# Transformer layer: two attention blocks, then routed and shared experts

A Trainium2 kernel in raw Bass, and a series of changes to it. Each change is traced through the code, then its result is given.

The kernel runs 16 tiles of 128 tokens through a three-stage software pipeline: stage a is causal attention, stage b is latent attention with a look-back window, and stage c is the router, the shared expert and the scatter of token rows into per-expert slots in DRAM. One `step` per engine works on tile `a`, `b` and `c` at once, and TensorE passes results through eight PSUM banks, four for stage a (`SA`), three for stage b (`SB`) and one for stage c (`SC`). Afterwards `run_experts` takes 16 experts through a ring of four SBUF buffers, with transposes, gate and up products, down products and an accumulating scatter into `y_dram`. Within these loops a hand-over is a semaphore count per tile or per expert, and `at` skips a wait whose threshold is the integer 0 or less.

## The inputs

The reference program's inputs, by name, type and shape:

~~~text
x: float32 [16, 128, 256]
ctx_2048: float32 [16, 128, 256]
itok_BxS_0_1023: int32 [16, 128]
L0_attn_W_qkv: float32 [768, 256]
L0_attn_W_o: float32 [256, 256]
L0_xattn_W_kvc: float32 [256, 64]
L0_xattn_W_dq: float32 [256, 96]
L0_xattn_W_uq: float32 [96, 2048]
L0_xattn_W_qr: float32 [96, 1024]
L0_xattn_W_uk: float32 [64, 2048]
L0_xattn_W_kr: float32 [64, 64]
L0_xattn_W_uv: float32 [64, 2048]
L0_xattn_W_o: float32 [2048, 256]
L0_ffn_gate_w: float32 [16, 256]
L0_ffn_w_gate: float32 [16, 256, 176]
L0_ffn_w_up: float32 [16, 256, 176]
L0_ffn_w_down: float32 [16, 176, 256]
L0_ffn_sw_gate: float32 [256, 352]
L0_ffn_sw_up: float32 [256, 352]
L0_ffn_sw_down: float32 [352, 256]
~~~

## The kernel

This version passes the check below. Parts that the changes do not touch are left out, as marked.

~~~python
from contextlib import ExitStack
import numpy as np
import concourse.bass as bass
from concourse import mybir
ALU = mybir.AluOpType
ACT = mybir.ActivationFunctionType
AX = mybir.AxisListType
F32 = mybir.dt.float32
BF16 = mybir.dt.bfloat16
I32 = mybir.dt.int32
U32 = mybir.dt.uint32
P = 128
TILES, CM = 16, 256
CC = CM // P
H, HD = 16, 16
VW = 32
KVC, QC, R = 64, 96, 64
XHD = 128
LOOKBACK = 8
NEG = -1e30
E, TOPK, EI, CAP = 16, 4, 176, 128
SI = 352
SH = SI // 2
ROWW = CM + E + 1
NTOK = TILES * P
SCALE_A = HD ** -0.5
SCALE_B = float(np.float32(1.0) / np.sqrt(XHD + R).astype(np.float32))
RMS_EPS = 1.1920929e-07
LN_EPS = 1e-5
NOSLOT = 4096
D_RING = 4
def layer(nc, io, y_out):
    ctx = ExitStack()
    with ctx:
        def sb(name, shape, dt=F32):
            return ctx.enter_context(nc.sbuf_tensor(name, shape, dt))
        def sem(name):
            return ctx.enter_context(nc.semaphore(name))
        slots_dram = nc.dram_tensor("slots_dram", (E * CAP, ROWW), F32, kind="Internal").ap()
        y_dram = [nc.dram_tensor(f"y{n}_dram", (NTOK + P, CM), F32, kind="Internal").ap() for n in range(2)]
# ... lines 41 to 138 left out
        sh_midT = sb("sh_midT", [P, 3, P])
        y_sb = sb("y_sb", [P, CM])
        ew = sb("ew", [P, D_RING, CC, 2 * EI])
        ewd = sb("ewd", [EI // 2, D_RING, 2, CM])
        ex = sb("ex", [P, D_RING, ROWW])
        etok = sb("etok", [P, D_RING], U32)
        exT = sb("exT", [P, 2, CC, P])
        e_exp = sb("e_exp", [P, 2, EI])
        e_act = sb("e_act", [P, 2, EI])
        e_mid = sb("e_mid", [P, 2, EI])
        e_midT = sb("e_midT", [EI // 2, 2, 2, P])
        e_out = sb("e_out", [P, 2, CM])
        uqT = score_b[:, 0:12, :].rearrange("p a b -> p (a b)").rearrange("p (h q) -> p h q", q=QC)
        ukT = prob_b[:, 0:8, :].rearrange("p a b -> p (a b)").rearrange("p (h q) -> p h q", q=KVC)
        uvT = prob_b[:, 8:16, :].rearrange("p a b -> p (a b)").rearrange("p (h q) -> p h q", q=KVC)
        wox_lo = prob_bT[:, :, :].rearrange("p a b -> p (a b)").rearrange("p (h o) -> p h o", o=CM)
        wox_hi = [q[:, :, :].rearrange("p a b -> p (a b)").rearrange("p (h o) -> p h o", o=CM) for q in (qq_e, qq_o)]
# ... lines 156 to 165 left out
        bank = [ctx.enter_context(nc.psum_tensor(f"bank{i}", [P, 512], F32)) for i in range(8)]
        SA, SB, SC = bank[0:4], bank[4:7], bank[7]
# ... lines 168 to 247 left out
        c_midT_psum = sem("c_midT_psum")
        c_midT = sem("c_midT")
        c_down = sem("c_down")
        c_y = sem("c_y")
        y_out_s = sem("y_out_s")
        ew_in = [sem(f"ew_in{i}") for i in range(D_RING)]
        ex_in = [sem(f"ex_in{i}") for i in range(D_RING)]
        d_xT_psum, d_xT = sem("d_xT_psum"), sem("d_xT")
        d_gu_psum, d_exp, d_mid = sem("d_gu_psum"), sem("d_exp"), sem("d_mid")
        d_midT_psum, d_midT = sem("d_midT_psum"), sem("d_midT")
        d_down, d_out = sem("d_down"), sem("d_out")
        d_added = [sem("d_added0"), sem("d_added1")]
        yl_in = [sem(f"yl_in{g}") for g in range(4)]
        e_var, e_rstd, e_done, final_out = sem("e_var"), sem("e_rstd"), sem("e_done"), sem("final_out")
        def at(eng, s, value):
            if not isinstance(value, int) or value > 0:
                eng.wait_ge(s, value)
        def link(eng, s, base):
            n = [0]
            def f(ins):
                n[0] += 1
                ins.then_inc(s, 1)
                eng.wait_ge(s, base + n[0])
            return f
        def two_ago(e, i, back):
            if isinstance(i, int):
                return e - 1
            return e - 1 if back <= 2 else e
        def alone(eng):
            eng.sem_inc(waited, 1)
        def earlier_pairs(i, k):
            return 2 * i + (k - 3) // 2
        def run_steps(step, eng):
            step(0, None, None)
            step(1, 0, None)
            step(2, 1, 0)
            with eng.Fori(3, TILES) as i:
                step(i, i - 1, i - 2)
            step(None, TILES - 1, TILES - 2)
            step(None, None, TILES - 1)
        def run_experts(step, eng):
            for k in range(D_RING):
                step(0, k)
            with eng.Fori(1, E // D_RING) as i:
                for k in range(D_RING):
                    step(i, k)
            for k in range(3):
                step(E // D_RING, k)
        def have(i, k, n):
            if isinstance(i, int):
                return 0 <= D_RING * i + k - n < E
            return True
        block = ctx.enter_context(nc.Block())
        @block.sync
        def _(eng):
# ... lines 303 to 306 left out
            def load(dst, name, s):
                eng.dma_start(dst[:, :, :], io[name].rearrange(chunked, p=P)).then_inc(s, 16)
            load_xT(0)
            load(wqkv, "wqkvT", wqkv_in)
            eng.dma_start(uqT, io["uqT"].rearrange("(h d) q -> d h q", d=XHD)).then_inc(wqk_in, 16)
            eng.dma_start(ukT, io["ukT"].rearrange("(h d) q -> d h q", d=XHD)).then_inc(wqk_in, 16)
            load(wkvc2, "wkvc2", wlate_in)
            load(wdq, "wdq", wlate_in)
            eng.dma_start(wkr2[:, :, :], io["wkr2"].rearrange("p (a n) -> p a n", a=2)).then_inc(wlate_in, 16)
            eng.dma_start(wqr[:, :, :], io["wqr"].rearrange("p (a n) -> p a n", a=2)).then_inc(wlate_in, 16)
            eng.dma_start(uvT, io["uvT"].rearrange("(h d) q -> d h q", d=XHD)).then_inc(wvo_in, 16)
            xo = io["wox"].rearrange("(h d) o -> d h o", d=XHD)
            eng.dma_start(wox_lo, xo[:, 0:8, :]).then_inc(wvo_in, 16)
# ... lines 320 to 323 left out
            load(wsh, "wsh", wlate_in)
            eng.dma_start(wshd[:, 0:2, :], io["wshd"][0:2 * P, :].rearrange(chunked, p=P)).then_inc(wlate_in, 16)
            eng.dma_start(wshd[0:SI - 2 * P, 2, :], io["wshd"][2 * P:SI, :]).then_inc(wlate_in, 16)
            eng.wait_ge(pool_zeros, 1)
            eng.dma_start(empty_row[:, ROWW - 1:ROWW].bitcast(I32), io["empty_no"]).then_inc(empty_in, 16)
            eng.wait_ge(empty_in, 16)
            for e in range(E):
                eng.dma_start(slots_dram[e * CAP:(e + 1) * CAP, :], empty_row).then_inc(zeros_out, 16)
            for y in y_dram:
                eng.dma_start(y[NTOK:NTOK + P, :], empty_row[:, 0:CM]).then_inc(zeros_out, 16)
            def load_expert(i, k):
                e = D_RING * i + k
                at(eng, d_gu_psum, e - D_RING + 1 if not isinstance(i, int) or i else 0)
                eng.dma_start(ew[:, k, :, :], io["ew"][bass.ds(e, 1), :, :].rearrange(
                    "e (c p) n -> p (e c) n", p=P)).then_inc(ew_in[k], 16)
                at(eng, d_down, e - D_RING + 1 if not isinstance(i, int) or i else 0)
                eng.dma_start(ewd[:, k, :, :], io["ewd"][bass.ds(e, 1), :, :].rearrange(
                    "e (c p) n -> p (e c) n", c=2)).then_inc(ew_in[k], 16)
            def load_slots(i, k):
                e = D_RING * i + k
                at(eng, d_out, e - D_RING + 1 if not isinstance(i, int) or i else 0)
                eng.dma_start(ex[:, k, :], slots_dram[bass.ds(e * CAP, CAP), :]).then_inc(ex_in[k], 16)
            for k in range(D_RING):
                load_expert(0, k)
            def store_shared(t):
                eng.wait_ge(c_y, t + 1)
                eng.dma_start(y_dram[0][bass.ds(t * P, P), :], row[:, 0:CM]).then_inc(y_out_s, 16)
                eng.dma_start(y_dram[1][bass.ds(t * P, P), :], y_sb[:, :]).then_inc(y_out_s, 16)
            def step(a, b, c):
                if a is not None and not (isinstance(a, int) and a == 0):
# ... lines 354 to 369 left out
            store_shared(TILES - 1)
            eng.wait_ge(c_sent, 16 * TOPK * TILES)
            for k in range(D_RING):
                load_slots(0, k)
            with eng.Fori(1, E // D_RING) as i:
                for k in range(D_RING):
                    load_expert(i, k)
                    load_slots(i, k)
            for n in range(2):
                eng.wait_ge(d_added[n], 16 * E // 2)
            tokens = "(g p j) c -> g p (j c)"
            ov = y_out.rearrange("b s c -> (b s) c").rearrange(tokens, p=P, j=4)
            for g in range(4):
                for n in range(2):
# ... lines 384 to 390 left out
        def _(eng):
# ... lines 392 to 414 left out
            def a_scores(t, g):
# ... lines 416 to 419 left out
                for j in range(4):
                    rows = slice(32 * j, 32 * j + HD)
                    mm = eng.matmul(SA[j][:, P * g:P * g + P], kT[rows, g, :], qT[rows, g, :],
                                    start=True, stop=True)
                mm.then_inc(a_score, 1)
            def a_values(t):
                eng.wait_ge(a_masked, 4 * t + 4)
# ... lines 427 to 448 left out
            def b_input(t):
# ... lines 450 to 456 left out
                for c in range(CC):
                    turn(SB[2][:, P * c:P * c + P], x1[:, P * c:P * c + P])
                for c in range(CC):
                    mm = eng.matmul(SB[2][:, CM:CM + P], wkvc2[:, c, :], ctxT[:, c, :],
                                    start=c == 0, stop=c == CC - 1)
                mm.then_inc(b_in_psum, 1)
            def b_latent(t):
                eng.wait_ge(b_in, t + 1)
                at(eng, b_res, t)
                for c in range(CC):
                    eng.matmul(SB[0][0:QC, 0:P], wdq[:, c, :], x1T[:, c, :], start=c == 0, stop=c == CC - 1)
                for s in range(2):
                    eng.matmul(SB[0][:, P * (1 + s):P * (2 + s)], wkr2[:, s, :], kk_e[0:KVC, :],
                               start=True, stop=True)
                turn(SB[0][:, 3 * P:3 * P + KVC], kk_e[0:KVC, :]).then_inc(b_qc_psum, 1)
            def b_queries(t, half):
                eng.wait_ge(b_qc, t + 1)
                for use, bk in enumerate((SB[1], SB[2], SB[0])):
                    if half == 1:
                        eng.wait_ge(b_rot, 4 * t + 1 + use) if use < 2 else eng.wait_ge(b_nope, 2 * t + 1)
                    elif use == 0:
                        at(eng, b_attT, 2 * t)
                    elif use == 2:
                        eng.wait_ge(b_keys, t + 1)
                    for j in range(4):
                        pair = slice(P * (4 * half + j), P * (4 * half + j) + P)
                        w = wqk[:, pair] if use == 2 else wqr[:, use, pair]
                        mm = eng.matmul(bk[:, P * j:P * j + P], w, qcT[:, :], start=True, stop=True)
                    mm.then_inc(b_q_psum, 1)
            def b_scores(t, g):
                if g % 2 == 0:
# ... lines 488 to 507 left out
            def b_values(t, half):
                eng.wait_ge(b_pT, 4 * t + 2 + 2 * half)
                for odd in range(2):
                    heads = prob_bT[:, 8 * half + odd:8 * half + 8:2, :]
                    mm = eng.matmul(SB[half][KVC * odd:KVC * odd + KVC, :].rearrange("p (j q) -> p j q", q=P),
                                    v_b[:, :], heads, start=True, stop=True)
                mm.then_inc(b_av, 1)
            def b_out(t, half):
                eng.wait_ge(b_attT, 2 * t + half + 1)
                for j in range(4 * half, 4 * half + 4):
                    mm = eng.matmul(SB[0][:, 0:CM], att_bT[:, j, :], wvo[:, j, :],
# ... lines 519 to 644 left out
            def expert(i, k):
                if have(i, k, 0):
                    e = D_RING * i + k
                    eng.wait_ge(ex_in[k], 16 * (i + 1))
                    at(eng, d_xT, two_ago(e, i, 0))
                    for c in range(CC):
                        mm = turn(bank[k % 2][:, P * c:P * c + P], ex[:, k, P * c:P * c + P])
                    mm.then_inc(d_xT_psum, 1)
                if have(i, k, 1):
                    e, s = D_RING * i + k - 1, (k - 1) % D_RING
                    eng.wait_ge(ew_in[s], 16 * 2 * (i + 1 if k >= 1 else i))
                    eng.wait_ge(d_xT, e + 1)
                    at(eng, d_mid, two_ago(e, i, 1 - k))
                    for c in range(CC):
                        mm = eng.matmul(bank[2 + s % 2][:, 0:2 * EI], exT[:, s % 2, c, :], ew[:, s, c, :],
                                        start=c == 0, stop=c == CC - 1)
                    mm.then_inc(d_gu_psum, 1)
                if have(i, k, 2):
                    e, s = D_RING * i + k - 2, (k - 2) % D_RING
                    eng.wait_ge(d_mid, e + 1)
                    at(eng, d_midT, two_ago(e, i, 2 - k))
                    for c in range(2):
                        mm = turn(bank[4 + s % 2][0:EI // 2, P * c:P * c + P],
                                  e_mid[:, s % 2, EI // 2 * c:EI // 2 * (c + 1)])
                    mm.then_inc(d_midT_psum, 1)
                if have(i, k, 3):
                    e, s = D_RING * i + k - 3, (k - 3) % D_RING
                    eng.wait_ge(d_midT, e + 1)
                    at(eng, d_out, two_ago(e, i, 3 - k))
                    for c in range(2):
                        mm = eng.matmul(bank[6 + s % 2][:, 0:CM], e_midT[:, s % 2, c, :], ewd[:, s, c, :],
                                        start=c == 0, stop=c == 1)
                    mm.then_inc(d_down, 1)
            eng.wait_ge(c_y, TILES)
            run_experts(expert, eng)
        @block.scalar
        def _(eng):
            def a_value_copy(t):
                eng.wait_ge(a_qkv, t + 1)
                at(eng, a_av, t)
                eng.activation(v_a[:, :, 0:HD], SA[1][:, 0:CM].rearrange("p (h d) -> p h d", d=HD),
                               ACT.Copy).then_inc(a_v, 1)
            def a_q_copy(t):
                eng.wait_ge(a_tr, 2 * t + 1)
                at(eng, a_score, 4 * t)
                eng.activation(qT[:, :, :], SA[2][:, :].rearrange("p (g q) -> p g q", q=P),
                               ACT.Copy).then_inc(a_qT, 1)
            def a_k_copy(t):
                eng.wait_ge(a_tr, 2 * t + 2)
                at(eng, a_score, 4 * t)
                eng.activation(kT[:, :, :], SA[3][:, :].rearrange("p (g q) -> p g q", q=P),
                               ACT.Copy).then_inc(a_kT, 1)
            def a_raw_copy(t):
                eng.wait_ge(a_av, t + 1)
                at(eng, a_raw_turned, t)
                eng.activation(att_raw[:, :, :], SA[0][:, :].rearrange("p (g q) -> p g q", q=P),
                               ACT.Copy).then_inc(a_raw, 1)
            def a_exps(t):
                eng.wait_ge(a_score, 4 * t + 4)
                at(eng, a_av, t)
                for j in range(4):
                    eng.activation(prob_a[:, 4 * j:4 * j + 4, :], SA[j][:, :].rearrange("p (g q) -> p g q", q=P),
                                   ACT.Exp, scale=SCALE_A).then_inc(a_exp, 1)
            def a_att_copy(t):
                eng.wait_ge(a_attT_psum, t + 1)
                at(eng, a_wo, t)
                eng.activation(att_aT[:, :, :], SA[3][:, 0:CM].rearrange("p (c q) -> p c q", q=P),
                               ACT.Copy).then_inc(a_attT, 1)
            def b_input_copy(t):
                eng.wait_ge(b_in_psum, t + 1)
                at(eng, b_qc_psum, t)
                at(eng, b_score_psum, 4 * t)
                eng.activation(x1T[:, :, :], SB[2][:, 0:CM].rearrange("p (c q) -> p c q", q=P), ACT.Copy)
                eng.activation(kk_e[0:KVC, :], SB[2][0:KVC, CM:CM + P], ACT.Copy)
                eng.activation(kk_o[KVC:2 * KVC, :], SB[2][KVC:2 * KVC, CM:CM + P], ACT.Copy).then_inc(b_in, 1)
            def b_latent_copy(t):
                eng.wait_ge(b_qc_psum, t + 1)
                at(eng, b_q_psum, 6 * t)
                at(eng, b_av, 2 * t)
                eng.activation(qcT[:, :], SB[0][0:QC, 0:P], ACT.Copy)
                eng.activation(v_b[:, :], SB[0][:, 3 * P:3 * P + KVC], ACT.Copy).then_inc(b_qc, 1)
            def b_nope_copy(t, half):
                eng.wait_ge(b_q_psum, 6 * t + 3 * half + 3)
                at(eng, b_score_psum, 4 * t)
                src = SB[0][:, :].rearrange("p (j q) -> p j q", q=P)
                eng.activation(qq_e[0:KVC, 4 * half:4 * half + 4, :], src[0:KVC], ACT.Copy)
                eng.activation(qq_o[KVC:2 * KVC, 4 * half:4 * half + 4, :], src[KVC:2 * KVC],
                               ACT.Copy).then_inc(b_nope, 1)
            def b_exps(t, g):
                eng.wait_ge(b_score, 4 * t + g + 1)
# ... lines 735 to 740 left out
            def b_prob_copy(t, g):
                eng.wait_ge(b_pT_psum, 4 * t + g + 1)
                at(eng, b_av, 2 * t)
                eng.activation(prob_bT[:, 4 * g:4 * g + 4, :], SB[(2 + g) % 3][:, :].rearrange(
                    "p (j q) -> p j q", q=P), ACT.Copy).then_inc(b_pT, 1)
            def b_att_copy(t, half):
                eng.wait_ge(b_av, 2 * t + half + 1)
                at(eng, b_wo, t)
                eng.activation(att_bT[:, 4 * half:4 * half + 4, :], SB[half][:, :].rearrange(
                    "p (j q) -> p j q", q=P), ACT.Copy).then_inc(b_attT, 1)
            def c_input_copy(t):
                eng.wait_ge(b_x2, t + 1)
                at(eng, c_sent, 16 * TOPK * t)
                at(eng, y_out_s, 32 * t)
                eng.activation(row[:, 0:CM], x2[:, :], ACT.Copy).then_inc(c_row, 1)
                eng.wait_ge(c_xT_psum, t + 1)
                at(eng, c_gu_psum, 2 * t)
                eng.activation(x2T[:, :, :], SC[:, 0:CM].rearrange("p (c q) -> p c q", q=P),
                               ACT.Copy).then_inc(c_xT, 1)
            def c_router_exp(t):
                eng.wait_ge(c_logit, t + 1)
                eng.wait_ge(c_top, t + 1)
                eng.activation(gexp[:, :], logit[:, :], ACT.Exp, bias=neg_top[:, :],
                               accum_out=gsum[:, :]).then_inc(c_gexp, 1)
# ... lines 765 to 768 left out
            def c_mid_copy(t):
                eng.wait_ge(c_midT_psum, t + 1)
                at(eng, c_down, t)
                eng.activation(sh_midT[:, 0:2, :], SC[:, 0:2 * P].rearrange("p (c q) -> p c q", q=P), ACT.Copy)
                eng.activation(sh_midT[0:SI - 2 * P, 2, :], SC[0:SI - 2 * P, 2 * P:3 * P],
                               ACT.Copy).then_inc(c_midT, 1)
            def copy_wqk():
                for b in range(2):
                    eng.wait_ge(wqk_psum, b + 1)
                    eng.activation(wqk[:, 512 * b:512 * b + 512], bank[4 + b][0:QC, :], ACT.Copy).then_inc(wqk_sb, 1)
            def copy_wvo():
                for n, b in enumerate((6, 7, 4, 5)):
                    eng.wait_ge(wvo_psum, n + 1)
                    eng.activation(wvo[:, 2 * n:2 * n + 2, :], bank[b][:, :].rearrange("p (j o) -> p j o", o=CM),
                                   ACT.Copy).then_inc(wvo_sb, 1)
            for dst, name in ((cos_a, "cos_a"), (sin_a, "sin_a"), (ident, "ident"), (cos_b, "cos_b"),
                              (sin_b, "sin_b"), (key_pos, "key_pos"), (slot_base, "slot_base"),
                              (expert_no, "expert_no"), (earlier, "earlier")):
                eng.dma_start(dst[:, :], io[name]).then_inc(const_in, 16)
            eng.dma_start(row[:, ROWW - 1:ROWW].bitcast(I32), io["token_no"]).then_inc(const_in, 16)
            eng.wait_ge(dve_setup, 4)
            def step(a, b, c):
                if b is not None:
                    b_input_copy(b)
                if a is not None:
                    a_value_copy(a)
                if b is None and c is None:
                    copy_wqk()
                if b is not None:
                    b_latent_copy(b)
                if c is not None:
                    c_input_copy(c)
                if b is not None:
                    b_nope_copy(b, 0)
                if c is not None:
                    c_router_exp(c)
                if b is not None:
                    b_nope_copy(b, 1)
                    b_exps(b, 0)
# ... lines 808 to 832 left out
                    b_att_copy(b, 1)
                if a is not None:
                    a_att_copy(a)
                if c is not None:
                    c_mid_copy(c)
            run_steps(step, eng)
            def expert(i, k):
                if have(i, k, 0):
                    e = D_RING * i + k
                    eng.wait_ge(d_xT_psum, e + 1)
                    at(eng, d_gu_psum, two_ago(e, i, 0))
                    eng.activation(exT[:, k % 2, :, :], bank[k % 2][:, 0:CM].rearrange("p (c q) -> p c q", q=P),
                                   ACT.Copy).then_inc(d_xT, 1)
                if have(i, k, 1):
                    e, s = D_RING * i + k - 1, (k - 1) % D_RING
                    eng.wait_ge(d_gu_psum, e + 1)
                    at(eng, d_mid, two_ago(e, i, 1 - k))
                    eng.activation(e_exp[:, s % 2, :], bank[2 + s % 2][:, 0:EI], ACT.Tanh, scale=0.5)\
                       .then_inc(d_exp, 1)
                if have(i, k, 2):
                    e, s = D_RING * i + k - 2, (k - 2) % D_RING
                    eng.wait_ge(d_midT_psum, e + 1)
                    at(eng, d_down, two_ago(e, i, 2 - k))
                    eng.activation(e_midT[:, s % 2, :, :], bank[4 + s % 2][0:EI // 2, 0:2 * P].rearrange(
                        "p (c q) -> p c q", q=P), ACT.Copy).then_inc(d_midT, 1)
            run_experts(expert, eng)
        @block.vector
        def _(eng):
# ... lines 861 to 875 left out
            def a_scale(t):
                eng.wait_ge(a_rs, t + 1)
                at(eng, a_tr, 2 * t)
                eng.tensor_tensor(qk_pad[:, :, 0:HD], qk_rot[:, :].rearrange("p (i d) -> p i d", d=HD),
                                  qk_rs[:, :, None].to_broadcast([P, 2 * H, HD]), ALU.mult).then_inc(a_qk, 1)
            def a_normalise(t):
                eng.wait_ge(a_raw_turned, t + 1)
                then = link(eng, chain_a_att, t)
                heads = SA[2][:, :].rearrange("p (h d) -> p h d", d=VW)
                then(eng.reciprocal(rec_a[:, :, None], heads[:, :, HD:HD + 1]))
                at(eng, a_attT_psum, t)
                eng.tensor_tensor(att_a[:, :].rearrange("p (h d) -> p h d", d=HD), heads[:, :, 0:HD],
                                  rec_a[:, :, None].to_broadcast([P, H, HD]), ALU.mult).then_inc(a_att, 1)
            def norm(which, res, out, then, var_s, rstd_s, t, done_s):
                then(eng.bn_stats(stats[which][:, :], res[:, :]))
                alone(eng)
                eng.bn_aggr(mv[which][:, :], stats[which][:, :]).then_inc(var_s, 1)
                eng.wait_ge(rstd_s, t + 1)
                eng.tensor_scalar(out[:, :], res[:, :], mv[which][:, 0:1], rstd[which][:, :],
                                  ALU.subtract, ALU.mult).then_inc(done_s, 1)
            def a_residual(t):
                eng.wait_ge(a_wo, t + 1)
                eng.wait_ge(x_in_s, 16 * (t + 1))
                eng.tensor_tensor(res_a[:, :], SA[1][:, 0:CM], x_in[:, :], ALU.add).then_inc(a_res, 1)
                eng.wait_ge(a_res, t + 1)
                at(eng, b_keep, t)
                at(eng, b_in_psum, t)
                norm("a", res_a, x1, link(eng, chain_a_norm, t), a_var, a_rstd, t, a_x1)
            def b_rotate_keys(t):
                eng.wait_ge(b_qc, t + 1)
                at(eng, b_score_psum, 4 * t)
                then = link(eng, chain_b_latent, t)
                eng.tensor_tensor(kr_cos[:, :], SB[0][:, P:2 * P], cos_b[:, :], ALU.mult)
                then(eng.tensor_tensor(kr_sin[:, :], SB[0][:, 2 * P:3 * P], sin_b[:, :], ALU.mult))
                eng.tensor_tensor(kk_e[R:2 * R, :], kr_cos[R:2 * R, :], kr_sin[R:2 * R, :], ALU.add)
                eng.tensor_tensor(kk_o[0:R, :], kr_cos[0:R, :], kr_sin[0:R, :], ALU.add).then_inc(b_keys, 1)
            def b_rotate(t, half):
                at(eng, b_rope, 4 * t)
                for use, dst, tab, bk in ((0, qr_cos, cos_b, SB[1]), (1, qr_sin, sin_b, SB[2])):
                    eng.wait_ge(b_q_psum, 6 * t + 3 * half + use + 1)
                    eng.tensor_tensor(dst[:, half, :].rearrange("p (j q) -> p j q", q=P),
                                      bk[:, :].rearrange("p (j q) -> p j q", q=P),
                                      tab[:, None, :].to_broadcast([P, 4, P]), ALU.mult).then_inc(b_rot, 1)
            def b_rotate_add(t, half):
                eng.wait_ge(b_rot, 4 * t + 2 * half + 2)
                at(eng, b_score_psum, 4 * t)
                for dst, rows in ((qq_e, slice(R, 2 * R)), (qq_o, slice(0, R))):
                    eng.tensor_tensor(dst[rows, 4 * half:4 * half + 4, :].rearrange("p j q -> p (j q)"),
                                      qr_cos[rows, half, :], qr_sin[rows, half, :], ALU.add).then_inc(b_rope, 1)
            def b_window(t):
                eng.wait_ge(seg_in, 16 * (t + 1))
                at(eng, b_score, 4 * t)
                then = link(eng, chain_b_mask, 3 * t)
                then(eng.tensor_copy(seg_f[:, :], seg[:, :]))
                then(eng.tensor_scalar(mask_d[:, :], key_pos[:, :], seg_f[:, :], None, ALU.subtract))
                then(eng.tensor_scalar(mask_b[:, :], mask_d[:, :], 0.0, NEG, ALU.is_gt, ALU.mult))
                eng.tensor_scalar(mask_d[:, :], mask_d[:, :], -float(LOOKBACK), NEG, ALU.is_lt, ALU.mult)\
                   .then_inc(b_mask, 1)
                eng.wait_ge(b_mask, 2 * t + 1)
                eng.tensor_tensor(mask_b[:, :], mask_b[:, :], mask_d[:, :], ALU.add).then_inc(b_mask, 1)
                eng.wait_ge(b_mask, 2 * t + 2)
            def b_maxima(t, g):
                eng.wait_ge(b_score_psum, 4 * t + g + 1)
                at(eng, b_prob, 4 * t)
                then = link(eng, chain_b_max, 4 * t + g)
                alone(eng)
                for j in range(4):
                    h = 4 * g + j
                    ins = eng.tensor_tensor_reduce(score_b[:, h, :], SB[(1 + g) % 3][:, P * j:P * j + P],
                                                   mask_b[:, :], SCALE_B, -3.0e38, ALU.add, ALU.max,
                                                   max_b[:, h:h + 1])
                then(ins)
                eng.tensor_scalar(negmax_b[:, 4 * g:4 * g + 4], max_b[:, 4 * g:4 * g + 4], -1.0, None,
                                  ALU.mult).then_inc(b_score, 1)
            def b_weigh(t, g):
                eng.wait_ge(b_prob, 4 * t + g + 1)
                heads = slice(4 * g, 4 * g + 4)
                link(eng, chain_b_att, 4 * t + g)(eng.reciprocal(rec_b[:, heads], den_b[:, heads]))
                eng.tensor_tensor(prob_b[:, heads, :], prob_b[:, heads, :],
                                  rec_b[:, heads, None].to_broadcast([P, 4, P]), ALU.mult).then_inc(b_weights, 1)
            def b_residual(t):
                eng.wait_ge(b_wo, t + 1)
                eng.wait_ge(b_keep, t + 1)
                eng.tensor_tensor(res_b[:, :], SB[0][:, 0:CM], x1_keep[:, :], ALU.add).then_inc(b_res, 1)
                eng.wait_ge(b_res, t + 1)
                at(eng, c_row, t)
                at(eng, c_xT_psum, t)
                norm("b", res_b, x2, link(eng, chain_b_norm, t), b_var, b_rstd, t, b_x2)
            def c_logits(t):
                eng.wait_ge(c_logit_psum, t + 1)
                at(eng, c_gexp, t)
                eng.tensor_copy(logit[:, :], SC[:, 0:E]).then_inc(c_logit, 1)
                eng.wait_ge(c_logit, t + 1)
                eng.tensor_reduce(neg_top[:, :], logit[:, :], AX.X, ALU.max, negate=True).then_inc(c_top, 1)
            def c_choose(t):
                eng.wait_ge(c_gexp, t + 1)
                then = link(eng, chain_c_choose, 14 * t)
                then(eng.reciprocal(grec[:, :], gsum[:, :]))
                then(eng.tensor_scalar(gprob[:, :], gexp[:, :], grec[:, :], None, ALU.mult))
                alone(eng)
                then(eng.max(top8[:, :], gprob[:, :]))
                alone(eng)
                then(eng.max_index(top_no[:, :], top8[:, :], gprob[:, :]))
                then(eng.tensor_copy(top_nof[:, :], top_no[:, :]))
                then(eng.tensor_scalar(chosen[:, 0, :], expert_no[:, :], top_nof[:, 0:1], None, ALU.is_equal))
                for k in range(1, TOPK):
                    then(eng.scalar_tensor_tensor(chosen[:, k % 2, :], expert_no[:, :], top_nof[:, k:k + 1],
                                                  chosen[:, (k - 1) % 2, :], ALU.is_equal, ALU.add))
                mask = chosen[:, (TOPK - 1) % 2, :]
                at(eng, c_rank, t)
                eng.tensor_copy(chosen_bf[:, :], mask).then_inc(c_chosen, 1)
                then(eng.tensor_tensor(wsel[:, :], gprob[:, :], mask, ALU.mult))
                then(eng.tensor_reduce(wsum[:, 0:1], wsel[:, :], AX.X, ALU.add))
                then(eng.tensor_scalar(wsum[:, 1:2], wsum[:, 0:1], 1e-20, None, ALU.add))
                then(eng.reciprocal(wrec[:, :], wsum[:, 1:2]))
                at(eng, c_sent, 16 * TOPK * t)
                then(eng.tensor_scalar(row[:, CM:CM + E], wsel[:, :], wrec[:, :], None, ALU.mult))
                eng.tensor_scalar(row[:, ROWW - 1:ROWW].bitcast(I32), row[:, ROWW - 1:ROWW].bitcast(I32),
                                  float(P), None, ALU.add).then_inc(c_row, 1)
            def c_slots(t):
                eng.wait_ge(c_rank, t + 1)
                then = link(eng, chain_c_slot, 3 * t)
                eng.tensor_tensor(slot_u[:, :], slot_base[:, :], SC[:, 0:E], ALU.subtract)
                then(eng.scalar_tensor_tensor(slot_v[:, :], SC[:, 0:E], float(CAP), chosen[:, (TOPK - 1) % 2, :],
                                              ALU.is_lt, ALU.mult))
                eng.tensor_tensor(seen_bf[:, :], seen_bf[:, :], chosen_bf[:, :], ALU.add)
                then(eng.tensor_tensor(slot_s[:, :], slot_u[:, :], slot_v[:, :], ALU.mult))
                alone(eng)
                then(eng.max(slot8[:, :], slot_s[:, :]))
                at(eng, c_sent, 16 * TOPK * t)
                eng.tensor_scalar(slot_no[:, :], slot8[:, :], -1.0, float(NOSLOT), ALU.mult, ALU.add)\
                   .then_inc(c_slot, 1)
            def c_middle(t, half):
                eng.wait_ge(c_gexp2, 2 * t + half + 1)
                then = link(eng, chain_c_mid, 2 * t + half)
                then(eng.scalar_tensor_tensor(sh_act[:, half, :], sh_exp[:, half, :], 1.0, SC[:, 0:SH],
                                              ALU.add, ALU.mult))
                at(eng, c_midT_psum, t)
                eng.scalar_tensor_tensor(sh_mid[:, SH * half:SH * half + SH], sh_act[:, half, :], 0.5,
                                         SC[:, SH:2 * SH], ALU.mult, ALU.mult).then_inc(c_mid, 1)
            def c_result(t):
                eng.wait_ge(c_down, t + 1)
                at(eng, y_out_s, 32 * t)
                eng.tensor_copy(y_sb[:, :], SC[:, 0:CM]).then_inc(c_y, 1)
# ... lines 1020 to 1026 left out
            def step(a, b, c):
                if a is not None:
                    a_rope(a)
                if b is not None:
                    b_rotate_keys(b)
                    b_window(b)
                    b_rotate(b, 0)
                if c is not None:
                    c_logits(c)
                if b is not None:
                    b_rotate_add(b, 0)
                    b_rotate(b, 1)
                    b_maxima(b, 0)
                if a is not None:
                    a_scale(a)
                if b is not None:
                    b_rotate_add(b, 1)
                    b_maxima(b, 1)
                if c is not None:
                    c_middle(c, 0)
                if b is not None:
                    b_weigh(b, 0)
                    b_maxima(b, 2)
                    b_weigh(b, 1)
                    b_maxima(b, 3)
                    b_weigh(b, 2)
                    b_weigh(b, 3)
                if c is not None:
                    c_choose(c)
                    c_middle(c, 1)
                if a is not None:
                    a_normalise(a)
                if c is not None:
                    c_slots(c)
                if a is not None:
                    a_residual(a)
                if b is not None:
                    b_residual(b)
                if c is not None:
                    c_result(c)
            run_steps(step, eng)
            def expert(i, k):
                if have(i, k, 1):
                    e, s = D_RING * i + k - 1, (k - 1) % D_RING
                    b = bank[2 + s % 2]
                    eng.wait_ge(d_exp, e + 1)
                    then = link(eng, chain_d_mid, e)
                    then(eng.scalar_tensor_tensor(e_act[:, s % 2, :], e_exp[:, s % 2, :], 1.0, b[:, 0:EI],
                                                  ALU.add, ALU.mult))
                    at(eng, d_midT_psum, two_ago(e, i, 1 - k))
                    eng.scalar_tensor_tensor(e_mid[:, s % 2, :], e_act[:, s % 2, :], 0.5, b[:, EI:2 * EI],
                                             ALU.mult, ALU.mult).then_inc(d_mid, 1)
                if have(i, k, 3):
                    e, s = D_RING * i + k - 3, (k - 3) % D_RING
                    eng.wait_ge(d_down, e + 1)
                    at(eng, d_added[s % 2], 16 * earlier_pairs(i, k))
                    eng.tensor_copy(etok[:, s:s + 1], ex[:, s, ROWW - 1:ROWW].bitcast(U32))
                    eng.tensor_scalar(e_out[:, s % 2, :], bank[6 + s % 2][:, 0:CM], ex[:, s, bass.ds(e + CM, 1)],
                                      None, ALU.mult).then_inc(d_out, 1)
            run_experts(expert, eng)
            for g in range(4):
                eng.wait_ge(yl_in[g], 32)
                then = link(eng, chain_e_norm, 2 * g)
                fin = fin_in[0][g]
# ... lines 1091 to 1104 left out
        def _(eng):
# ... lines 1106 to 1114 left out
            def b_copy(t):
                eng.wait_ge(a_x1, t + 1)
                at(eng, b_res, t)
                alone(eng)
                eng.tensor_copy(x1_keep[:, :], x1[:, :]).then_inc(b_keep, 1)
            def a_root(t):
                eng.wait_ge(a_ss, t + 1)
                at(eng, a_qk, t)
                root(qk_ss[:, :], qk_ms[:, :], qk_rs[:, :], chain_a_rs, t, a_rs, RMS_EPS, 1.0 / HD)
            def a_causal(t):
                for j in range(4):
                    eng.wait_ge(a_exp, 4 * t + j + 1)
                    alone(eng)
                    pj = prob_a[:, 4 * j:4 * j + 4, :]
                    eng.affine_select(out=pj, in_=pj, compare_op=ALU.is_ge, fill=zero, base=0,
                                      pattern=[[0, 4], [1, P]], channel_multiplier=-1).then_inc(a_masked, 1)
# ... lines 1131 to 1138 left out
            def c_send(t):
                eng.wait_ge(c_slot, t + 1)
                eng.wait_ge(c_row, 2 * t + 2)
                if isinstance(t, int) and t == 0:
                    eng.wait_ge(zeros_out, 16 * (E + 2))
                alone(eng)
                for k in range(TOPK):
                    eng.indirect_dma_start(
                        out=slots_dram[:, :], out_offset=bass.IndirectOffsetOnAxis(ap=slot_no[:, k:k + 1], axis=0),
                        in_=row[:, :], in_offset=None, bounds_check=last_slot, oob_is_err=False)\
                       .then_inc(c_sent, 16)
            zero = eng.to_reg(0.0)
            last_slot, last_row = eng.to_reg(E * CAP - 1), eng.to_reg(NTOK + P - 1)
            eng.memset(ex[:, :, :], 0.0).then_inc(pool_zeros, 1)
            eng.memset(minus_half[:, :], -0.5).then_inc(pool_zeros, 1)
            eng.wait_ge(pool_zeros, 2)
            def step(a, b, c):
                if b is not None:
                    b_copy(b)
                if a is not None:
                    a_root(a)
                    a_causal(a)
                if c is not None:
                    c_send(c)
                if a is not None:
                    a_norm_root(a)
                if b is not None:
                    b_norm_root(b)
            run_steps(step, eng)
            def expert(i, k):
                if have(i, k, 3):
                    e, s = D_RING * i + k - 3, (k - 3) % D_RING
                    eng.wait_ge(d_out, e + 1)
                    at(eng, d_added[s % 2], 16 * earlier_pairs(i, k))
                    alone(eng)
                    eng.indirect_dma_start(
                        out=y_dram[s % 2][:, :],
                        out_offset=bass.IndirectOffsetOnAxis(ap=etok[:, s:s + 1], axis=0),
                        in_=e_out[:, s % 2, :], in_offset=None, bounds_check=last_row, oob_is_err=True,
                        compute_op=ALU.add).then_inc(d_added[s % 2], 16)
            eng.wait_ge(y_out_s, 32 * TILES)
            run_experts(expert, eng)
# ... lines 1181 to 1183 left out
def _tables():
# ... lines 1185 to 1187 left out
    sign_a = np.tile(np.array([-1, 1], np.float32), HD // 2)
    half = R // 2
    inv_b = (1.0 / np.float32(10000.0) ** (np.arange(half, dtype=np.float32) / np.float32(half))).astype(np.float32)
    ang_b = np.tile((pos[:, None] * inv_b[None, :]).T, (4, 1))
    sign_b = np.tile(np.repeat(np.array([-1, 1], np.float32), half), 2)[:, None]
    p = np.arange(P)
    return {
        "ident": np.eye(P, dtype=np.float32),
        "cos_a": np.tile(np.cos(ang_a), (1, 2 * H)).astype(np.float32),
        "sin_a": np.tile(np.sin(ang_a) * sign_a, (1, 2 * H)).astype(np.float32),
        "cos_b": np.cos(ang_b).astype(np.float32),
        "sin_b": (np.sin(ang_b) * sign_b).astype(np.float32),
        "key_pos": np.tile(p.astype(np.float32), (P, 1)),
        "slot_base": np.tile((NOSLOT - CAP * np.arange(E)).astype(np.float32), (P, 1)),
        "expert_no": np.tile(np.arange(E, dtype=np.float32), (P, 1)),
# ... lines 1203 to 1206 left out
def _layouts(i):
    T = np.ascontiguousarray
# ... lines 1209 to 1234 left out
def kernel(**inputs):
# ... lines 1236 to 1239 left out
    for name, a in {**_layouts({k: np.asarray(v) for k, v in inputs.items()}), **_tables()}.items():
        arrays[f"in_{name}"] = a
        io[name] = nc.dram_tensor(f"in_{name}", a.shape, mybir.dt.from_np(a.dtype), kind="ExternalInput").ap()
    y = nc.dram_tensor("out_y", (TILES, P, CM), F32, kind="ExternalOutput").ap()
# ... lines 1244 to 1247 left out
~~~

## The check

Each version is built for the chip and then run in the instruction-level simulator with its race detector on. The run must end, and the outputs must be finite and agree with the reference within bounds. A version can fail by a data race (a PSUM bank conflict among them), a semaphore race, a deadlock, NaN or inf, wrong values, a read of memory that it has not written, or a refusal by the build. The simulator fills memory that was never written with NaN and refuses most reads of bytes that still belong to an earlier tile.

## Change 1, to the kernel above

~~~diff
--- before.py
+++ after.py
@@ -462,7 +462,7 @@
                 mm.then_inc(b_in_psum, 1)
             def b_latent(t):
                 eng.wait_ge(b_in, t + 1)
-                at(eng, b_res, t)
+                at(eng, b_attT, 2 * t)
                 for c in range(CC):
                     eng.matmul(SB[0][0:QC, 0:P], wdq[:, c, :], x1T[:, c, :], start=c == 0, stop=c == CC - 1)
                 for s in range(2):
@@ -902,7 +902,7 @@
                 at(eng, b_in_psum, t)
                 norm("a", res_a, x1, link(eng, chain_a_norm, t), a_var, a_rstd, t, a_x1)
             def b_rotate_keys(t):
-                eng.wait_ge(b_qc, t + 1)
+                eng.wait_ge(b_qc_psum, t + 1)
                 at(eng, b_score_psum, 4 * t)
                 then = link(eng, chain_b_latent, t)
                 eng.tensor_tensor(kr_cos[:, :], SB[0][:, P:2 * P], cos_b[:, :], ALU.mult)
~~~

The change makes `b_latent` wait on `b_attT` at `2 * t` where it waited on `b_res`, and makes `b_rotate_keys` wait on `b_qc_psum` where it waited on `b_qc`. Two things are to be checked: whether `b_residual` of the previous tile has read `SB[0]` before `b_latent` overwrites it, and whether `b_latent_copy` and `b_rotate_keys` never access bank `SB[0]` at the same time.

`b_att_copy` raises `b_attT` twice per tile, so `2 * t` is reached when its half 1 for tile `t - 1` ends. `b_out` for that half waits for this very count before it writes `SB[0]`, and `b_residual` reads the sums after `b_wo`. The new wait is met before the read starts and does not order it. At `t = 0` the wait is skipped, so this fault begins at tile 1.

In `step(1, 0, None)`, `b_latent(0)` raises `b_qc_psum` to 1. ScalarE's `b_latent_copy(0)` then reads `SB[0]` twice, columns 0 to 127 and 384 to 447, and only the second read raises `b_qc`. VectorE's `b_rotate_keys(0)` now waits for the same `b_qc_psum` of 1, and `at(eng, b_score_psum, 4 * t)` is skipped. It reads `SB[0][:, P:2 * P]`.

One increment frees both engines onto `bank[4]`, all partitions. The Trainium skill's page "PSUM — Partial Sum Buffer" states that two engines on one bank and quadrant collide, reads against reads and disjoint columns included. The reads race at tile 0, one step before the first fault.

Verdict: it fails with a data race.

Result: the version failed with a data race.

~~~text
PsumBankConflict: PSUM bank conflict (core 0): DVE READ(bank4) and the earlier Activation READ(bank4) both use PSUM bank 4, partitions 0-31, and nothing orders them: the earlier instruction is Activation instruction #31 and engine DVE is only synchronized with Activation instructions through #28. Two engines may not access one 2048-byte PSUM bank within the same 32-partition quadrant at the same time, reads included and whether or not their bytes overlap (here partitions 0-127 on Activation and 0-127 on DVE): the bank is one single-ported RAM per partition and the hardware does not arbitrate. On trn2 the NEFF runs to completion and NRT reports TRAINIUM_NC_ERROR_TYPE_PSUM_COLLISION (NRT_EXEC_COMPLETED_WITH_ERR, code 1004), a colliding read can return corrupted data and a colliding Activation or DVE write is mostly dropped; measured for every pairing of a PE write, an Activation read or write and a DVE read or write in one block, clean across quadrants and across banks. Order the two with a semaphore wait, or put them on different banks. (neuron-cc's scheduler fences such pairs, in a pass concourse does not run; Tile serializes the accesses to each PSUM bank.)
[cut]
~~~

## Change 2, to the kernel above

~~~diff
--- before.py
+++ after.py
@@ -462,7 +462,7 @@
                 mm.then_inc(b_in_psum, 1)
             def b_latent(t):
                 eng.wait_ge(b_in, t + 1)
-                at(eng, b_res, t)
+                at(eng, b_attT, 2 * t)
                 for c in range(CC):
                     eng.matmul(SB[0][0:QC, 0:P], wdq[:, c, :], x1T[:, c, :], start=c == 0, stop=c == CC - 1)
                 for s in range(2):
~~~

The change replaces the wait of `b_latent` on `b_res` at `t` by a wait on `b_attT` at `2 * t`. Two things are to be checked: whether some remaining wait orders the read of `SB[0]` in `b_residual` before the next tile's `b_latent` matmuls, and whether `b_attT` at `2 * t` covers every ScalarE read of `SB[0]` for the previous tile.

`b_residual(t - 1)` reads `SB[0][:, 0:CM]` in the `tensor_tensor` that itself raises `b_res`. VectorE's `step` runs `a_residual(a)` before `b_residual(b)`, so `a_x1` reaches `t + 1` just before that read. `b_in` at `t + 1` follows from `b_input`, which turns the `x1` of `a_residual(t)`, and by that route reaches no further into VectorE's queue. GpSimd's `b_copy(t)` waits for `b_res` at `t`, but its `b_keep` of `t + 1` releases `a_residual(t + 1)`, a tile later. `b_attT` at `2 * t` is what `b_out(t - 1, 1)` waits for before it writes the sums that `b_residual` reads, so it is met before the read starts.

ScalarE's reads are covered: `b_values` for half 1 waits `b_pT` at four copies per tile, `b_att_copy` follows through `b_av`, and the count `2 * t` needs both halves.

At tile 1, `b_latent(1)` can write `SB[0][0:QC, 0:P]` while `b_residual(0)` still reads columns 0 to 255 of the same bank. That is a data race on `bank[4]`.

Verdict: it fails with a data race.

Result: the version failed with a data race.

~~~text
PsumBankConflict: PSUM bank conflict (core 0): PE WRITE(bank4) and the earlier DVE READ(bank4) both use PSUM bank 4, partitions 0-31, and nothing orders them: the earlier instruction is DVE instruction #93 and engine PE is only synchronized with DVE instructions through #92. Two engines may not access one 2048-byte PSUM bank within the same 32-partition quadrant at the same time, reads included and whether or not their bytes overlap (here partitions 0-127 on DVE and 0-95 on PE): the bank is one single-ported RAM per partition and the hardware does not arbitrate. On trn2 the NEFF runs to completion and NRT reports TRAINIUM_NC_ERROR_TYPE_PSUM_COLLISION (NRT_EXEC_COMPLETED_WITH_ERR, code 1004), a colliding read can return corrupted data and a colliding Activation or DVE write is mostly dropped; measured for every pairing of a PE write, an Activation read or write and a DVE read or write in one block, clean across quadrants and across banks. Order the two with a semaphore wait, or put them on different banks. (neuron-cc's scheduler fences such pairs, in a pass concourse does not run; Tile serializes the accesses to each PSUM bank.)
[cut]
~~~

## Change 3, to the kernel above

~~~diff
--- before.py
+++ after.py
@@ -700,7 +700,7 @@
                 eng.activation(att_raw[:, :, :], SA[0][:, :].rearrange("p (g q) -> p g q", q=P),
                                ACT.Copy).then_inc(a_raw, 1)
             def a_exps(t):
-                eng.wait_ge(a_score, 4 * t + 4)
+                eng.wait_ge(a_score, t + 1)
                 at(eng, a_av, t)
                 for j in range(4):
                     eng.activation(prob_a[:, 4 * j:4 * j + 4, :], SA[j][:, :].rearrange("p (g q) -> p g q", q=P),
@@ -717,12 +717,6 @@
                 eng.activation(x1T[:, :, :], SB[2][:, 0:CM].rearrange("p (c q) -> p c q", q=P), ACT.Copy)
                 eng.activation(kk_e[0:KVC, :], SB[2][0:KVC, CM:CM + P], ACT.Copy)
                 eng.activation(kk_o[KVC:2 * KVC, :], SB[2][KVC:2 * KVC, CM:CM + P], ACT.Copy).then_inc(b_in, 1)
-            def b_latent_copy(t):
-                eng.wait_ge(b_qc_psum, t + 1)
-                at(eng, b_q_psum, 6 * t)
-                at(eng, b_av, 2 * t)
-                eng.activation(qcT[:, :], SB[0][0:QC, 0:P], ACT.Copy)
-                eng.activation(v_b[:, :], SB[0][:, 3 * P:3 * P + KVC], ACT.Copy).then_inc(b_qc, 1)
             def b_nope_copy(t, half):
                 eng.wait_ge(b_q_psum, 6 * t + 3 * half + 3)
                 at(eng, b_score_psum, 4 * t)
@@ -788,16 +782,15 @@
             eng.dma_start(row[:, ROWW - 1:ROWW].bitcast(I32), io["token_no"]).then_inc(const_in, 16)
             eng.wait_ge(dve_setup, 4)
             def step(a, b, c):
-                if b is not None:
-                    b_input_copy(b)
                 if a is not None:
                     a_value_copy(a)
                 if b is None and c is None:
                     copy_wqk()
                 if b is not None:
-                    b_latent_copy(b)
+                    b_input_copy(b)
                 if c is not None:
                     c_input_copy(c)
+                    c_router_exp(c)
                 if b is not None:
                     b_nope_copy(b, 0)
                 if c is not None:
~~~

The change lowers the `a_score` threshold in `a_exps`, deletes `b_latent_copy` and its call, moves `b_input_copy` after `a_value_copy`, and adds a `c_router_exp` call after `c_input_copy`. Two things are to be checked: whether `qcT` and `v_b` are written and `b_qc` incremented for each tile, and whether `a_score` at `t + 1` means that all four groups of tile `t` are in `SA`.

The deleted `b_latent_copy` held the activations into `qcT` and `v_b`, and the second of them raised `b_qc`. `b_queries` and `b_rotate_keys` still execute `eng.wait_ge(b_qc, t + 1)`. In `step(1, 0, None)` TensorE would stop at `b_queries(0, 0)` and VectorE at `b_rotate_keys(0)`, both needing 1 from a count of 0. This deadlock belongs to the second step.

`step(0, None, None)` comes first and runs stage a alone. `a_scores(0, g)` issues four matmuls, one into each of `SA[0]` to `SA[3]`, at columns `P * g:P * g + P`. Only the last raises `a_score`, so a tile gives four increments, one per group. `a_exps(0)` now waits for 1, and `at(eng, a_av, t)` is skipped at 0.

Its first activation reads `SA[0][:, :]`, all 512 columns, when only group 0 is known to be complete. Groups 1 to 3 do not wait for these exponentials, since the removed threshold `4 * t + 4` started them after all four groups. TensorE can still be writing columns 128 to 511 of `bank[0]` while ScalarE reads it: a data race in the first step.

Verdict: it fails with a data race.

Result: the version failed with a data race.

~~~text
PsumBankConflict: PSUM bank conflict (core 0): Activation READ(bank0) and the earlier PE WRITE(bank0) both use PSUM bank 0, partitions 0-31, and nothing orders them: the earlier instruction is PE instruction #37 and engine Activation is only synchronized with PE instructions through #32. Two engines may not access one 2048-byte PSUM bank within the same 32-partition quadrant at the same time, reads included and whether or not their bytes overlap (here partitions 0-127 on PE and 0-127 on Activation): the bank is one single-ported RAM per partition and the hardware does not arbitrate. On trn2 the NEFF runs to completion and NRT reports TRAINIUM_NC_ERROR_TYPE_PSUM_COLLISION (NRT_EXEC_COMPLETED_WITH_ERR, code 1004), a colliding read can return corrupted data and a colliding Activation or DVE write is mostly dropped; measured for every pairing of a PE write, an Activation read or write and a DVE read or write in one block, clean across quadrants and across banks. Order the two with a semaphore wait, or put them on different banks. (neuron-cc's scheduler fences such pairs, in a pass concourse does not run; Tile serializes the accesses to each PSUM bank.)
[cut]
~~~

## Change 4, to the kernel above

~~~diff
--- before.py
+++ after.py
@@ -142,6 +142,7 @@
         ewd = sb("ewd", [EI // 2, D_RING, 2, CM])
         ex = sb("ex", [P, D_RING, ROWW])
         etok = sb("etok", [P, D_RING], U32)
+        e_weight = sb("e_weight", [P, D_RING])
         exT = sb("exT", [P, 2, CC, P])
         e_exp = sb("e_exp", [P, 2, EI])
         e_act = sb("e_act", [P, 2, EI])
@@ -251,6 +252,8 @@
         c_y = sem("c_y")
         y_out_s = sem("y_out_s")
         ew_in = [sem(f"ew_in{i}") for i in range(D_RING)]
+        ewd_in = [sem(f"ewd_in{i}") for i in range(D_RING)]
+        d_copied = sem("d_copied")
         ex_in = [sem(f"ex_in{i}") for i in range(D_RING)]
         d_xT_psum, d_xT = sem("d_xT_psum"), sem("d_xT")
         d_gu_psum, d_exp, d_mid = sem("d_gu_psum"), sem("d_exp"), sem("d_mid")
@@ -336,12 +339,10 @@
                 at(eng, d_gu_psum, e - D_RING + 1 if not isinstance(i, int) or i else 0)
                 eng.dma_start(ew[:, k, :, :], io["ew"][bass.ds(e, 1), :, :].rearrange(
                     "e (c p) n -> p (e c) n", p=P)).then_inc(ew_in[k], 16)
-                at(eng, d_down, e - D_RING + 1 if not isinstance(i, int) or i else 0)
-                eng.dma_start(ewd[:, k, :, :], io["ewd"][bass.ds(e, 1), :, :].rearrange(
-                    "e (c p) n -> p (e c) n", c=2)).then_inc(ew_in[k], 16)
             def load_slots(i, k):
                 e = D_RING * i + k
-                at(eng, d_out, e - D_RING + 1 if not isinstance(i, int) or i else 0)
+                at(eng, d_copied, e - D_RING + 1 if not isinstance(i, int) or i else 0)
+                at(eng, d_xT_psum, e - D_RING + 1 if not isinstance(i, int) or i else 0)
                 eng.dma_start(ex[:, k, :], slots_dram[bass.ds(e * CAP, CAP), :]).then_inc(ex_in[k], 16)
             for k in range(D_RING):
                 load_expert(0, k)
@@ -373,8 +374,8 @@
                 load_slots(0, k)
             with eng.Fori(1, E // D_RING) as i:
                 for k in range(D_RING):
+                    load_slots(i, k)
                     load_expert(i, k)
-                    load_slots(i, k)
             for n in range(2):
                 eng.wait_ge(d_added[n], 16 * E // 2)
             tokens = "(g p j) c -> g p (j c)"
@@ -652,7 +653,7 @@
                     mm.then_inc(d_xT_psum, 1)
                 if have(i, k, 1):
                     e, s = D_RING * i + k - 1, (k - 1) % D_RING
-                    eng.wait_ge(ew_in[s], 16 * 2 * (i + 1 if k >= 1 else i))
+                    eng.wait_ge(ew_in[s], 16 * (i + 1 if k >= 1 else i))
                     eng.wait_ge(d_xT, e + 1)
                     at(eng, d_mid, two_ago(e, i, 1 - k))
                     for c in range(CC):
@@ -669,6 +670,7 @@
                     mm.then_inc(d_midT_psum, 1)
                 if have(i, k, 3):
                     e, s = D_RING * i + k - 3, (k - 3) % D_RING
+                    eng.wait_ge(ewd_in[s], 16 * (i + 1 if k >= 3 else i))
                     eng.wait_ge(d_midT, e + 1)
                     at(eng, d_out, two_ago(e, i, 3 - k))
                     for c in range(2):
@@ -836,8 +838,15 @@
                 if c is not None:
                     c_mid_copy(c)
             run_steps(step, eng)
+            def load_down(i, k):
+                e = D_RING * i + k
+                if not isinstance(i, int) or i:
+                    eng.wait_ge(d_down, e - D_RING + 1)
+                eng.dma_start(ewd[:, k, :, :], io["ewd"][bass.ds(e, 1), :, :].rearrange(
+                    "e (c p) n -> p (e c) n", c=2)).then_inc(ewd_in[k], 16)
             def expert(i, k):
                 if have(i, k, 0):
+                    load_down(i, k)
                     e = D_RING * i + k
                     eng.wait_ge(d_xT_psum, e + 1)
                     at(eng, d_gu_psum, two_ago(e, i, 0))
@@ -1076,12 +1085,18 @@
                     at(eng, d_midT_psum, two_ago(e, i, 1 - k))
                     eng.scalar_tensor_tensor(e_mid[:, s % 2, :], e_act[:, s % 2, :], 0.5, b[:, EI:2 * EI],
                                              ALU.mult, ALU.mult).then_inc(d_mid, 1)
+                if have(i, k, 1):
+                    e, s = D_RING * i + k - 1, (k - 1) % D_RING
+                    eng.wait_ge(ex_in[s], 16 * (i + 1 if k >= 1 else i))
+                    at(eng, d_added[s % 2], 16 * earlier_pairs(i, k))
+                    eng.tensor_copy(etok[:, s:s + 1], ex[:, s, ROWW - 1:ROWW].bitcast(U32))
+                    eng.tensor_copy(e_weight[:, s:s + 1], ex[:, s, bass.ds(e + CM, 1)]).then_inc(d_copied, 1)
                 if have(i, k, 3):
                     e, s = D_RING * i + k - 3, (k - 3) % D_RING
+                    eng.wait_ge(d_copied, e + 1)
                     eng.wait_ge(d_down, e + 1)
                     at(eng, d_added[s % 2], 16 * earlier_pairs(i, k))
-                    eng.tensor_copy(etok[:, s:s + 1], ex[:, s, ROWW - 1:ROWW].bitcast(U32))
-                    eng.tensor_scalar(e_out[:, s % 2, :], bank[6 + s % 2][:, 0:CM], ex[:, s, bass.ds(e + CM, 1)],
+                    eng.tensor_scalar(e_out[:, s % 2, :], bank[6 + s % 2][:, 0:CM], e_weight[:, s:s + 1],
                                       None, ALU.mult).then_inc(d_out, 1)
             run_experts(expert, eng)
             for g in range(4):
~~~

The change loads `ewd` from the scalar queue under `ewd_in`, copies token and weight into `etok` and `e_weight` two stages earlier, and frees `ex` on `d_copied` and `d_xT_psum`. Two things are to be checked: whether the early copy's `d_added` threshold covers the scatter still reading `etok[:, s:s + 1]`, and whether `d_copied` and `d_xT_psum` together cover every reader of `ex[:, k, :]` before `load_slots`.

VectorE's early copy handles `e = D_RING * i + k - 1`. `earlier_pairs(i, k)` equals `e // 2 - 1`, the number of experts of that parity up to `e - 4`, the previous owner of column `s`. Expert 7 (`i = 2`, `k = 0`) waits for 32 on `d_added[1]`, experts 1 and 3. GpSimd waits for all earlier scatters of a parity before issuing one, so each count is exact. That scatter followed `d_out`, so the old `e_weight` column has been read too.

`ex[:, k, :]` is read by TensorE's two `turn` calls, which end in `d_xT_psum`, and by VectorE's two copies, which end in `d_copied`; the scaling now reads `e_weight`. Each count rises once per expert, so `e - D_RING + 1` means that expert `e - 4` has finished with the slot.

`ew_in` and `ewd_in` each gain 16 per round, as their waits assume. `load_down(1, 0)` needs `d_down` at 1 from TensorE's trip 3, which needs ScalarE's trips 0 to 2 only, so no circle forms. Every reuse is ordered.

Verdict: it passes the check.

Result: the version passed the check.
